# A change to a kernel

A Trainium2 kernel in raw Bass. Each change is traced through the code before it is run; then its result is given, and at the end why.

## The kernel

This version passes the check below. Parts that the changes do not touch are left out, as marked.

~~~python
from contextlib import ExitStack
import concourse.bass as bass
from concourse import mybir
def two_layer_graph_attention(nc, x, adj, W0, a0, Qw, Qb, Kw, Kb, Vw, Vb, a1, Pw, Pb, out):
    f32 = mybir.dt.float32
    bf16 = mybir.dt.bfloat16
    i8 = mybir.dt.int8
    i32 = mybir.dt.int32
    ALU = mybir.AluOpType
    ACT = mybir.ActivationFunctionType
    AX = mybir.AxisListType
    N, F = x.shape
    P = 128
    NT = N // P
    CH = 512
    NI = N // CH
    IB = CH // P
    KC, _, H = a1.shape
    HD = H * F
    CL = KC + 1
    KH = CL * H
    KHV = KC * H
    DC = HD // P
    NQ = H // 4
    G8 = 8
    NG = NT // G8
    SLOPE = 0.2
    EPS = 1e-5
    ABSENT = 1e30
    x_v = x.rearrange("(t p) f -> p t f", p=P)
    out_v = out.rearrange("(t p) f -> p t f", p=P)
    adj_v = adj.rearrange("(m p) j -> m p j", p=P)
    code_dram = nc.dram_tensor("code_scratch", (NI * P, NT * CH), i8).ap()
    x1_dram = nc.dram_tensor("x1_scratch", (NI * P, IB * F), f32).ap()
    shift_dram = nc.dram_tensor("shift_scratch", (NI * P, IB * KH), f32).ap()
    r_dram = nc.dram_tensor("r_scratch", (KH, N), f32).ap()
    ctx = ExitStack()
    with ctx:
        def sem(name):
            return ctx.enter_context(nc.semaphore(name))
        def sb(scope, name, shape, dt):
            return scope.enter_context(nc.sbuf_tensor(name, shape, dt))
        identF = sb(ctx, "identF", [P, P], f32)
# ... lines 44 to 56 left out
        identB = sb(wsc, "identB", [P, P], bf16)
        onesB = sb(wsc, "onesB", [P, 1], bf16)
        stat = sb(wsc, "stat", [P, 5, NT], f32)
        flagcol = sb(wsc, "flagcol", [P, 4], f32)
        xs = sb(wsc, "xs", [P, NT, F], f32)
        h0 = sb(wsc, "h0", [P, NT, F], f32)
        l0 = ExitStack()
        raw = sb(l0, "raw", [P, IB, N], i32)
        abf = sb(l0, "abf", [P, 2, N], bf16)
        code0 = sb(l0, "code0", [P, NT, CH], i8)
        pos0 = sb(l0, "pos0", [P, NT, CH], i8)
        r0 = sb(l0, "r0", [P, N], f32)
        share0 = sb(l0, "share0", [P, N], f32)
        sq0 = share0[:, 0:NT * F].rearrange("p (t f) -> p t f", f=F)
        h0T = share0[0:F, :]
        T0 = share0[:, 0:4 * CH].rearrange("p (s i) -> p s i", i=CH)
        wh = sb(l0, "wh", [P, NT, F + 2], f32)
        w0s = sb(l0, "w0s", [F, F + 2], f32)
        w0T = sb(l0, "w0T", [F, F], f32)
        a0s = sb(l0, "a0s", [F, 2], f32)
        wrep = sb(l0, "wrep", [F, P], f32)
        W0e = sb(l0, "W0e", [P, NT, F + 1], f32)
        th0 = sb(l0, "th0", [P, NT], f32)
        d0 = sb(l0, "d0", [P, NT], f32)
        dm = sb(l0, "dm", [P, 4], f32)
        whsum = sb(l0, "whsum", [P, F], f32)
        whmean = sb(l0, "whmean", [P, F], f32)
        A0s = sb(l0, "A0s", [F + 1, CH], f32)
        fin0 = sb(l0, "fin0", [P, 4, IB, F], f32)
        den0 = sb(l0, "den0", [P, 4, IB], f32)
        l0.close()
# ... lines 88 to 94 left out
        LL = sb(pre, "LL", [P, NT, KH], f32)
# ... lines 96 to 110 left out
        R = sb(l1, "R", [P, 2, H, CH], f32)
        T = sb(l1, "T", [P, 2, H, CH], f32)
# ... lines 113 to 117 left out
        M = sb(l1, "M", [P, 2, CH], bf16)
        accS = sb(l1, "accS", [P, 6, CH], f32)
        accT = sb(l1, "accT", [P, IB, H, F], f32)
        O = sb(l1, "O", [P, IB, H, F], f32)
# ... lines 122 to 131 left out
        ps = ctx.enter_context(nc.psum_tensor("ps", [P, 8, CH], f32))
# ... lines 133 to 139 left out
        dmax_in, dmax_out, dshift, dexp = sem("dmax_in"), sem("dmax_out"), sem("dshift"), sem("dexp")
        rrow_ps, rrow_z, rrow_done = sem("rrow_ps"), sem("rrow_z"), sem("rrow_done")
        w0_ready, mean_in, mean_ps, mean_sb = sem("w0_ready"), sem("mean_in"), sem("mean_ps"), sem("mean_sb")
        raw_ld = [sem(f"raw_ld{b}") for b in range(IB)]
        cast_done, blk_done, tg_done, ev_done = sem("cast_done"), sem("blk_done"), sem("tg_done"), sem("ev_done")
        pos_done, code_st = sem("pos_done"), sem("code_st")
        t0_made, t0_used = sem("t0_made"), sem("t0_used")
        a0_sb, a0_tr, a0_fin = sem("a0_sb"), sem("a0_tr"), sem("a0_fin")
        flag_ps, flag_sum, flag_tot, flag_done = sem("flag_ps"), sem("flag_sum"), sem("flag_tot"), sem("flag_done")
# ... lines 149 to 167 left out
            def __init__(self, eng, s):
                self.eng, self.s, self.n = eng, s, 0
            def __call__(self, ins):
                self.n += 1
                ins.then_inc(self.s, 1)
                self.eng.wait_ge(self.s, self.n)
        def held(eng, s, value):
            eng.wait_ge(s, value)
            eng.sem_inc(passed, 1)
        def layernorm(dve, link, src, cen, sq, which):
            s, mean, v, rr, t = (stat[:, n, :] for n in range(5))
            def wide(a):
                return a.unsqueeze(2).to_broadcast([P, NT, F])
# ... lines 181 to 199 left out
            def body(I, peeled):
                for e in range(u):
                    for c in range(n):
                        s = e * n + c
                        step(I * (u * n) + s, I * (u * n // 2) + s // 2, I * u + e, c, peeled and s == 0,
                             s % 2, peeled and s < 2)
# ... lines 206 to 209 left out
        def both_paths(eng, engine_type, program):
            eng.wait_ge(flag_done, 1)
            flag = eng.value_load(flagi[0:1, 0:1], min_val=0, max_val=1)
            with eng.If(flag < 1):
                program([0, 1])
            with eng.Else():
                program(list(range(KC)) + [-1])
        block = ctx.enter_context(nc.Block())
        @block.sync
        def _(sp):
            sp.dma_start(xs[:, :, :], x_v).then_inc(ld_x, 16)
            sp.dma_start(w0s[:, 0:F], W0).then_inc(ld_w0, 16)
            for half in range(2):
                sp.dma_start(a0s[:, half:half + 1], a0[half * F:(half + 1) * F, :]).then_inc(ld_w0, 16)
            with sp.Fori(0, NI) as ic:
                for b in range(IB):
                    sp.wait_ge(cast_done, ic * IB + b + 1)
                    sp.dma_start(raw[:, b, :], adj_v[bass.ds(ic * IB + b, 1), :, :].rearrange("a p j -> p (a j)"))\
                        .then_inc(raw_ld[b], 16)
            sp.wait_ge(ln_done, 2)
            sp.dma_start(x1_dram.rearrange("(c p) f -> p c f", p=P),
                         xs[:, :, :].rearrange("p (c b) f -> p c (b f)", b=IB)).then_inc(x1_st, 16)
            sp.wait_ge(rT_done, NI)
            sp.dma_start(r_dram, rT[:, :]).then_inc(rT_st, 16)
            sp.wait_ge(shift_ok, 1)
            sp.dma_start(shift_dram.rearrange("(c p) f -> p c f", p=P),
                         LL[:, :, :].rearrange("p (c b) k -> p c (b k)", b=IB)).then_inc(shift_st, 16)
            sp.wait_ge(x1_st, 16)
            sp.wait_ge(rT_st, 16)
            sp.wait_ge(shift_st, 16)
            sp.wait_ge(code_st, 16 * NI)
            sp.sem_inc(pre_end, 1)
            sp.wait_ge(pre_end, 5)
            def program(kvals):
                n = len(kvals)
                def step(S, half, ic, c, first, par, early):
                    if not early:
                        sp.wait_ge(t_made, (S - 1) * (NT * NQ))
                    k = c
                    sp.dma_start(R[:, par, :, :],
                                 r_dram[k * H:(k + 1) * H, bass.ds(ic * CH, CH)].partition_broadcast(P))\
                        .then_inc(r_ld[par], 16)
                    if c == 0:
                        for hf in range(2):
                            if not first:
                                held(sp, mask_made, S * NT - (1 - hf) * (NT // 2))
                            w = NT // 2
                            sp.dma_start(code[:, hf * w:(hf + 1) * w, :],
                                         code_dram[bass.ds(ic * P, P), hf * w * CH:(hf + 1) * w * CH]
                                         .rearrange("p (t i) -> p t i", t=w)).then_inc(code_ld[hf], 16)
                class_steps(sp, kvals, step, lambda S, ic: None)
            both_paths(sp, "SP", program)
        @block.gpsimd
        def _(pool):
# ... lines 264 to 270 left out
            nc.gpsimd.memset(zerosB[:, :], 0.0).then_inc(consts, 1)
            nc.gpsimd.memset(onesB[:, :], 1.0).then_inc(consts, 1)
            nc.gpsimd.memset(onesF[:, :], 1.0).then_inc(consts, 1)
            for c in range(CL):
                nc.gpsimd.memset(classneg[:, c:c + 1], float(-c if c < KC else 1)).then_inc(consts, 1)
            pool.wait_ge(dmax_in, 1)
            nc.gpsimd.partition_all_reduce(dm[:, 1:2], dm[:, 0:1], P, bass.bass_isa.ReduceOp.max)\
                .then_inc(dmax_out, 1)
            with pool.Fori(0, NI) as ic:
                held(pool, ev_done, (ic + 1) * (IB * NG))
                pool.dma_start(code_dram[bass.ds(ic * P, P), :], code0[:, :, :].rearrange("p t i -> p (t i)"))\
                    .then_inc(code_st, 16)
            pool.wait_ge(flag_sum, 1)
            nc.gpsimd.partition_all_reduce(flagcol[:, 3:4], flagcol[:, 2:3], P, bass.bass_isa.ReduceOp.max)\
                .then_inc(flag_tot, 1)
            pool.wait_ge(pre_end, 5)
            pbase = link.n
            def program(kvals):
                n = len(kvals)
                def stage(S, c, q, u, early=False):
                    jt = q * 2 + u
                    if not early:
                        held(pool, pe_quad, (S * NT + jt - 1) * NQ)
                    dj = dd[:, bass.ds(jt, 1), c * H:(c + 1) * H].rearrange("p a h -> p (a h)")
                    nc.gpsimd.tensor_tensor(Ws[:, u, :, :],
                                            vp[:, bass.ds(jt, 1), :].rearrange("p a (h f) -> p (a h) f", h=H),
                                            dj.unsqueeze(2).to_broadcast([P, H, F]), ALU.mult).then_inc(w_staged, 1)
                    nc.gpsimd.tensor_copy(Ds[:, u, :, :], dj.unsqueeze(2).to_broadcast([P, H, 32]))\
                        .then_inc(w_staged, 1)
                PER = 3 * 2 * IB
                CSTEPS = 20
                def scales(S, ic, c):
                    held(pool, accT_done, S * 6)
                    held(pool, shift_ld, (ic + 1) * 16)
                    L = shift[:, :, c * H:(c + 1) * H]
# ... lines 306 to 308 left out
                    def wide(a):
                        return a.rearrange("p (b h) -> p b h", h=H)
# ... lines 311 to 343 left out
                def merge(S, c, piece, count):
                    A = accT[:, :, :, :].rearrange("p b (q h) f -> p (b q) h f", q=NQ)[:, bass.ds(piece, 1), :, :]\
# ... lines 346 to 348 left out
                    def factor(w):
                        return ab[:, w, :].rearrange("p (a h) -> p a h", h=4)[:, bass.ds(piece, 1), :]\
                            .rearrange("p a h -> p (a h)").unsqueeze(2).to_broadcast([P, 4, F])
# ... lines 352 to 362 left out
                FST = 6
                def finish(ic, ib, count):
                    rb = rden[:, :].rearrange("p (b h) -> p b h", h=H)[:, bass.ds(ib, 1), :]\
                        .rearrange("p a h -> p (a h)").unsqueeze(2).to_broadcast([P, H, F])
                    Ob = O[:, bass.ds(ib, 1), :, :].rearrange("p a h f -> p (a h) f")
                    rs = res[:, bass.ds(ib, 1), :].rearrange("p a f -> p (a f)")
                    xb = x1c[:, bass.ds(ib, 1), :].rearrange("p a f -> p (a f)")
                    t = tmp
                    seq = [lambda: nc.gpsimd.tensor_tensor(t[:, :, :], Ob, rb, ALU.mult),
                           lambda: nc.gpsimd.tensor_tensor(t[:, 0:4, :], t[:, 0:4, :], t[:, 4:8, :], ALU.add),
                           lambda: nc.gpsimd.tensor_tensor(t[:, 0:2, :], t[:, 0:2, :], t[:, 2:4, :], ALU.add),
                           lambda: nc.gpsimd.tensor_tensor(t[:, 0, :], t[:, 0, :], t[:, 1, :], ALU.add),
                           lambda: nc.gpsimd.tensor_tensor(t[:, 0, :], t[:, 0, :], pb[:, :], ALU.add),
                           lambda: nc.gpsimd.tensor_tensor(rs, t[:, 0, :], xb, ALU.add)]
                    for m, f in enumerate(seq):
                        f().then_inc(fstep, 1)
                        held(pool, fstep, count + m + 1)
                def store(ic):
                    pool.dma_start(out_v[:, bass.ds(ic * IB, IB), :], res[:, :, :]).then_inc(out_st, 16)
                def shifts(ic):
                    pool.dma_start(shift[:, :, :].rearrange("p b k -> p (b k)"), shift_dram[bass.ds(ic * P, P), :])\
                        .then_inc(shift_ld, 16)
# ... lines 385 to 415 left out
                def tail(S, ic):
                    pool.dma_start(x1c[:, :, :].rearrange("p b f -> p (b f)"), x1_dram[ic * P:(ic + 1) * P, :])\
                        .then_inc(x1_ld, 16)
                    scales(S, ic, n - 1)
                    with pool.Fori(0, 2 * IB) as q:
                        merge(S, n - 1, q, (S - 1) * PER + q * 3)
                    pool.wait_ge(rden_ok, NI)
                    pool.wait_ge(x1_ld, NI * 16)
                    with pool.Fori(0, IB) as q:
                        finish(ic, q, ic * (FST * IB) + q * FST)
                    store(ic)
                    pool.wait_ge(out_st, NI * 16)
# ... lines 428 to 430 left out
        def _(act):
            link = Chain(act, astep)
            for dst, w, bvec in ((qw, Qw, Qb), (kw, Kw, Kb), (vw, Vw, Vb)):
                act.dma_start(dst[0:F, :], w).then_inc(ld_l1, 16)
                act.dma_start(dst[F:F + 1, :], bvec.unsqueeze(0)).then_inc(ld_l1, 16)
            for k in range(KC):
                act.dma_start(av[:, :, k, :], a1[k].rearrange("(c p) h -> p c h", p=P)).then_inc(ld_l1, 16)
# ... lines 438 to 440 left out
            nc.scalar.activation(stat[:, 4, :], stat[:, 2, :], ACT.Sqrt).then_inc(ln_std, 1)
            act.wait_ge(dshift, 1)
            nc.scalar.activation(th0[:, :], d0[:, :], ACT.Exp, scale=1.0 - SLOPE).then_inc(dexp, 1)
            nc.scalar.activation(W0e[:, :, F], d0[:, :], ACT.Exp, scale=SLOPE).then_inc(dexp, 1)
            for g in range(NI):
                act.wait_ge(rrow_z, g + 1)
                nc.scalar.activation(r0[:, g * CH:(g + 1) * CH], r0[:, g * CH:(g + 1) * CH], ACT.Exp,
                                     scale=-(1.0 - SLOPE)).then_inc(rrow_done, 1)
            def cast(ic, b):
                m = ic * IB + b
                act.wait_ge(raw_ld[b], (ic + 1) * 16)
                act.wait_ge(blk_done, m + 1)
                nc.scalar.activation(abf[:, b % 2, :], raw[:, b, :], ACT.Copy).then_inc(cast_done, 1)
            def positive(ic, b):
                act.wait_ge(ev_done, (ic * IB + b + 1) * NG)
                nc.scalar.activation(pos0[:, :, b * P:(b + 1) * P], code0[:, :, b * P:(b + 1) * P], ACT.Relu)\
                    .then_inc(pos_done, 1)
            act.sem_inc(cast_done, IB)
            with act.Fori(0, NI) as ic:
                cast(ic, 0)
                cast(ic, 1)
                act.wait_ge(t0_made, ic * NT + 1)
                for b in range(IB):
                    positive(ic, b)
                    if b + 2 < IB:
                        cast(ic, b + 2)
            act.wait_ge(elu_in, 1)
            nc.scalar.activation(sq1[:, :, :], sq1[:, :, :], ACT.Exp).then_inc(elu_exp, 1)
            act.wait_ge(ln_var, 2)
            nc.scalar.activation(stat[:, 4, :], stat[:, 2, :], ACT.Sqrt).then_inc(ln_std, 1)
            for g in range(NI):
                act.wait_ge(aT_z, g + 1)
                nc.scalar.activation(rT[:, g * CH:(g + 1) * CH], rT[:, g * CH:(g + 1) * CH], ACT.Exp,
                                     scale=-(1.0 - SLOPE)).then_inc(rT_done, 1)
            act.wait_ge(tab_in, 1)
            nc.scalar.activation(th[:, :, :], bt[:, :, :], ACT.Exp, scale=1.0 - SLOPE).then_inc(tab_exp, 1)
            nc.scalar.activation(dd[:, :, :], bt[:, :, :], ACT.Exp, scale=SLOPE).then_inc(tab_exp, 1)
            act.wait_ge(x1_st, 16)
            for t in range(NT):
                act.wait_ge(vp_ps, t + 1)
                nc.scalar.activation(vp[:, t, :], ps[:, 4 + t % 4, :], ACT.Copy).then_inc(vp_sb, 1)
            act.wait_ge(vp_sb, NT)
            act.wait_ge(tab_exp, 2)
            act.sem_inc(pre_end, 1)
            act.wait_ge(pre_end, 5)
            def program(kvals):
                n = len(kvals)
                def mask(S, c, q, u, early=False):
                    jt = q * 2 + u
                    num = S * NT + jt
                    if not early:
                        act.wait_ge(mask_made, num - 1)
                        held(act, t_made, (num - 1) * NQ)
                    nc.scalar.activation(Mt[:, u, :], code[:, bass.ds(jt, 1), :].rearrange("p a i -> p (a i)"),
                                         ACT.Abs, bias=classneg[:, c:c + 1]).then_inc(abs_done, 1)
                    act.wait_ge(abs_done, num + 1)
                    nc.scalar.activation(M[:, u, :], Mt[:, u, :], ACT.Relu, bias=onesF[:, 0:1], scale=-1.0)\
                        .then_inc(mask_made, 1)
                def factors(ic, c):
                    act.wait_ge(ab_arg, ic * (n - 1) + c)
                    nc.scalar.activation(ab[:, :, :], abarg[:, :, :], ACT.Exp).then_inc(ab_done, 1)
                def transposed_sums(S, b):
                    act.wait_ge(acc_tr, S * 6 + b + 1)
                    tr = ps[:, 6 + b % 2, :].rearrange("p (b c) -> p b c", b=IB)
                    if b % 3 < 2:
                        pair = (b // 3) * 2 + b % 3
                        dst, src = accT[:, :, 2 * pair:2 * pair + 2, :], tr.rearrange("p b (h f) -> p b h f", f=F)
                    else:
                        Q = b // 3
                        dst, src = denT[:, :, Q * 4:Q * 4 + 4], tr.rearrange("p b (h r) -> p b h r", r=32)[:, :, :, 0]
                    nc.scalar.activation(dst, src, ACT.Copy).then_inc(accT_done, 1)
                def evacuate(S, begin=False):
                    act.wait_ge(pe_quad, (S + 1) * (NT * NQ))
                    for b in range(6):
                        if not begin:
                            act.wait_ge(acc_tr, (S - 1) * 6 + b + 1)
                        nc.scalar.activation(accS[:, b, :], ps[:, b, :], ACT.Copy).then_inc(acc_ev, 1)
# ... lines 518 to 543 left out
                def tail(S, ic):
                    evacuate(S - 1)
                    act.wait_ge(merged, (S - 1) * (3 * 2 * IB))
                    for b in range(6):
                        transposed_sums(S - 1, b)
                    factors(ic, n - 1)
# ... lines 550 to 552 left out
        def _(dve):
# ... lines 554 to 559 left out
            nc.vector.tensor_copy(w0s[:, F:F + 2], ps[0:F, 5, 0:2]).then_inc(wa_sb, 1)
            nc.vector.tensor_copy(wrep[:, :], ps[0:F, 5, 0:1].to_broadcast([F, P])).then_inc(wa_sb, 1)
            for g in range(NI):
                dve.wait_ge(hT_ps, g + 1)
                nc.vector.tensor_copy(h0T[:, g * CH:(g + 1) * CH], ps[0:F, g % 4, :]).then_inc(hT_sb, 1)
            for g in range(NI):
                dve.wait_ge(wh_ps, g + 1)
# ... lines 567 to 569 left out
            dve.wait_ge(wh_sb, NI)
            nc.vector.tensor_reduce(dm[:, 0:1], wh[:, :, F + 1], AX.X, ALU.max).then_inc(dmax_in, 1)
            nc.vector.tensor_reduce(whsum[:, :], wh[:, :, 0:F].rearrange("p t f -> p f t"), AX.X, ALU.add)\
                .then_inc(mean_in, 1)
            dve.wait_ge(dmax_out, 1)
            nc.vector.tensor_scalar(d0[:, :], wh[:, :, F + 1], dm[:, 1:2], None, ALU.subtract).then_inc(dshift, 1)
            for g in range(NI):
                dve.wait_ge(rrow_ps, g + 1)
                nc.vector.tensor_scalar(r0[:, g * CH:(g + 1) * CH], ps[:, g % 4, :], dm[:, 1:2], 0.0, ALU.add,
                                        ALU.max).then_inc(rrow_z, 1)
            dve.wait_ge(dexp, 2)
            nc.vector.tensor_tensor(W0e[:, :, 0:F], wh[:, :, 0:F], W0e[:, :, F:F + 1].to_broadcast([P, NT, F]),
                                    ALU.mult).then_inc(w0_ready, 1)
            dve.wait_ge(mean_ps, 1)
            nc.vector.tensor_copy(whmean[:, :], ps[:, 7, 0:F]).then_inc(mean_sb, 1)
            dve.wait_ge(rrow_done, NI)
            dve.wait_ge(mean_sb, 1)
            vbase = link.n
            FIN = 9
            dve.sem_inc(t0_made, 1)
            with dve.Fori(0, NI) as ic:
                for b in range(IB):
                    for g in range(NG):
                        m = (ic * IB + b) * NG + g
                        dve.wait_ge(tg_done, m + 1)
                        src = ps[:, g, :].bitcast(bf16).rearrange("p (t i) -> p t i", i=P)
                        nc.vector.tensor_scalar(code0[:, g * G8:(g + 1) * G8, b * P:(b + 1) * P], src, float(KC - 1),
                                                -1.0, ALU.min, ALU.max).then_inc(ev_done, 1)
                dve.wait_ge(pos_done, (ic + 1) * IB)
                for jt in range(NT):
                    if jt >= 4:
                        dve.wait_ge(t0_used, ic * NT + jt - 2)
                    else:
                        dve.wait_ge(t0_used, ic * NT + 1)
                    nc.vector.scalar_tensor_tensor(out=T0[:, jt % 4, :], in0=r0[:, bass.ds(ic * CH, CH)],
                                                   scalar=th0[:, jt:jt + 1], in1=pos0[:, jt, :], op0=ALU.max,
                                                   op1=ALU.min).then_inc(t0_made, 1)
                dve.wait_ge(t0_used, (ic + 1) * NT + 1)
                dve.wait_ge(code_st, (ic + 1) * 16)
                nc.vector.tensor_copy(A0s[:, :], ps[0:F + 1, 5, :]).then_inc(a0_sb, 1)
                dve.wait_ge(a0_tr, ic + 1)
                at = ps[:, 6, 0:IB * (F + 1)].rearrange("p (b f) -> p b f", f=F + 1)
                dn, pres, absent, rec = (den0[:, m, :] for m in range(4))
                def wide(a):
                    return a.unsqueeze(2).to_broadcast([P, IB, F])
# ... lines 615 to 626 left out
                for m, f in enumerate(seq):
                    f().then_inc(a0_fin, 1)
                    dve.wait_ge(a0_fin, ic * FIN + m + 1)
            dve.wait_ge(code_st, NI * 16)
            dve.wait_ge(flag_ps, 1)
            link(nc.vector.tensor_tensor(flagscr[:, :], ps[:, 4, 0:P], identF[:, :], ALU.mult))
            link(nc.vector.tensor_reduce(flagcol[:, 0:1], flagscr[:, :], AX.X, ALU.add))
# ... lines 634 to 637 left out
            nc.vector.tensor_copy(flagi[:, :], flagcol[:, 3:4]).then_inc(flag_done, 1)
            nc.vector.tensor_scalar(sq1[:, :, :], h0[:, :, :], 0.0, None, ALU.min).then_inc(elu_in, 1)
            link(nc.vector.scalar_tensor_tensor(out=xs[:, :, :], in0=h0[:, :, :], scalar=0.0, in1=xs[:, :, :],
                                                op0=ALU.max, op1=ALU.add))
# ... lines 642 to 690 left out
            def program(kvals):
                n = len(kvals)
                def probs(S, c, par, q, u, early=False):
                    jt = q * 2 + u
                    num = S * NT + jt
                    dve.wait_ge(mask_made, num + 1)
                    for h in range(H):
                        if h % 4 == 0 and not early:
                            dve.wait_ge(pe_quad, (num - 2) * NQ + h // 4 + 1)
                        last = nc.vector.scalar_tensor_tensor(
                            out=T[:, u, h, :], in0=R[:, par, h, :],
                            scalar=th[:, bass.ds(jt, 1), c * H + h:c * H + h + 1].rearrange("p a b -> p (a b)"),
                            in1=M[:, u, :], op0=ALU.max, op1=ALU.mult)
                        if h % 4 == 3:
                            last.then_inc(t_made, 1)
                def recip(S, ic):
                    dve.wait_ge(den_fin, ic + 1)
                    nc.vector.reciprocal(rden[:, :], den[:, :]).then_inc(rden_ok, 1)
                def step(S, half, ic, c, first, par, early):
                    dve.wait_ge(r_ld[par], (half + 1) * 16)
                    probs(S, c, par, 0, 0, first)
                    probs(S, c, par, 0, 1, first)
                    probs(S, c, par, 1, 0)
                    probs(S, c, par, 1, 1)
                    with dve.Fori(1, NT // 4) as q2:
                        for e in range(2):
                            probs(S, c, par, q2 * 2 + e, 0)
                            probs(S, c, par, q2 * 2 + e, 1)
                    if c == 0 and not first:
                        recip(S, ic - 1)
                class_steps(dve, kvals, step, lambda S, ic: recip(S, ic))
            both_paths(dve, "DVE", program)
        @block.tensor
        def _(pe):
# ... lines 725 to 729 left out
            def transposed(src, done, base):
                for g in range(NI):
                    if base + g >= 4:
                        pe.wait_ge(hT_sb, base + g - 3)
                    for b in range(IB):
                        last = nc.tensor.transpose(ps[0:F, g % 4, b * P:(b + 1) * P], src[:, g * IB + b, :],
                                                   identF[:, :])
                    last.then_inc(hT_ps, 1)
            pe.wait_ge(ln_done, 1)
            transposed(h0, ln_done, 0)
            pe.wait_ge(wa_sb, 2)
            for g in range(NI):
# ... lines 742 to 744 left out
                for b in range(IB):
                    t = g * IB + b
                    last = nc.tensor.matmul(ps[:, 4 + g % 4, b * (F + 2):(b + 1) * (F + 2)],
                                            h0T[:, t * P:(t + 1) * P], w0s[:, :], start=True, stop=True)
                last.then_inc(wh_ps, 1)
            for g in range(NI):
                if g >= 4:
# ... lines 752 to 754 left out
            pe.wait_ge(mean_in, 1)
            pe.wait_ge(wh_sb, NI)
            nc.tensor.matmul(ps[:, 7, 0:F], meanmat[:, :], whsum[:, :], start=True, stop=True).then_inc(mean_ps, 1)
            pe.wait_ge(w0_ready, 1)
            pe.wait_ge(rrow_z, NI)
            nc.tensor.matmul(ps[:, 4, 0:P + 1], zerosB[:, 0:P], zerosB[:, :], start=True, stop=False,
                             skip_group_check=True)
            pe.sem_inc(blk_done, 2)
            pe.sem_inc(t0_used, 1)
            with pe.Fori(0, NI) as ic:
                for b in range(IB):
                    pe.wait_ge(cast_done, (ic + 1) * IB + b + 1)
                    for g in range(NG):
                        if b > 0:
                            pe.wait_ge(ev_done, (ic * IB + b - 1) * NG + g + 1)
                        for e in range(G8):
                            j = (g * G8 + e) * P
                            blk = abf[:, b % 2, j:j + P]
                            dst = ps[:, g, :].bitcast(bf16)[:, e * P:(e + 1) * P]
                            last = nc.tensor.transpose(dst, blk, identB[:, :])
                            nc.tensor.matmul(ps[:, 4, 0:P], blk, blk, start=False, stop=False, skip_group_check=True)
                            summed = nc.tensor.matmul(ps[:, 4, P:P + 1], blk, onesB[:, :], start=False, stop=False,
                                                      skip_group_check=True)
                        last.then_inc(tg_done, 1)
                    summed.then_inc(blk_done, 1)
                for jt in range(NT):
                    pe.wait_ge(t0_made, ic * NT + jt + 2)
                    nc.tensor.matmul(ps[0:F + 1, 5, :], W0e[:, jt, :], T0[:, jt % 4, :], start=(jt == 0),
                                     stop=(jt == NT - 1)).then_inc(t0_used, 1)
                pe.wait_ge(a0_sb, ic + 1)
                for b in range(IB):
                    last = nc.tensor.transpose(ps[:, 6, b * (F + 1):(b + 1) * (F + 1)], A0s[:, b * P:(b + 1) * P],
                                               identF[0:F + 1, 0:F + 1])
                last.then_inc(a0_tr, 1)
            nc.tensor.matmul(ps[:, 4, 0:P + 1], zerosB[:, 0:P], zerosB[:, :], start=False, stop=True,
                             skip_group_check=True).then_inc(flag_ps, 1)
            pe.wait_ge(ld_l1, 16 * (6 + KC + 2))
            pe.wait_ge(flag_sum, 1)
            pe.wait_ge(a0_fin, NI * 9)
            for w, bank in ((qw, 4), (kw, 5)):
                for c in range(DC):
                    last = nc.tensor.transpose(ps[:, bank, c * (F + 1):(c + 1) * (F + 1)], w[:, c * P:(c + 1) * P],
                                               identF[0:F + 1, 0:F + 1])
                last.then_inc(wT_ps, 1)
            for h in range(H):
                last = nc.tensor.transpose(ps[0:F, 6 + h // 4, (h % 4) * (F + 1):(h % 4 + 1) * (F + 1)],
                                           vw[:, h * F:(h + 1) * F], identF[0:F + 1, 0:F + 1])
            last.then_inc(wT_ps, 1)
            pe.wait_ge(wT_sb, 4)
            for w, bank, half in ((qT, 4, 0), (kT, 5, 1)):
# ... lines 805 to 847 left out
            def program(kvals):
                n = len(kvals)
                def products(S, q, u, begin, end, first=False):
                    jt = q * 2 + u
                    num = S * NT + jt
                    pe.wait_ge(w_staged, (num + 1) * 2)
                    for Q in range(NQ):
                        pe.wait_ge(t_made, num * NQ + Q + 1)
                        if begin and not first:
                            pe.wait_ge(acc_ev, (S - 1) * 6 + 3 * Q + 3)
                        for hh in range(4):
                            h = 4 * Q + hh
                            p0 = F * (hh % 2)
                            nc.tensor.matmul(ps[p0:p0 + F, 3 * Q + hh // 2, :], Ws[:, u, h, :], T[:, u, h, :],
                                             start=begin, stop=end)
                        for hh in range(4):
                            h = 4 * Q + hh
                            last = nc.tensor.matmul(ps[32 * hh:32 * hh + 32, 3 * Q + 2, :], Ds[:, u, h, :], T[:, u, h, :],
                                                    start=begin, stop=end, tile_position=(0, 32 * hh))
                        last.then_inc(pe_quad, 1)
                def transposed_sums(S, b, skip=False):
                    pe.wait_ge(acc_ev, S * 6 + b + 1)
                    if not skip:
                        pe.wait_ge(accT_done, S * 6 + b - 1)
                    for i in range(IB):
                        last = nc.tensor.transpose(ps[:, 6 + b % 2, i * P:(i + 1) * P],
                                                   accS[:, b, i * P:(i + 1) * P], identF[:, :])
                    last.then_inc(acc_tr, 1)
                def step(S, half, ic, c, first, par, early):
                    for q in range(3):
                        products(S, q, 0, q == 0, False, first)
                        products(S, q, 1, False, False)
                        if not first:
                            for b in (2 * q, 2 * q + 1):
                                transposed_sums(S - 1, b, early and b < 2)
                    products(S, 3, 0, False, False)
                    products(S, 3, 1, False, False)
                    with pe.Fori(2, NT // 4 - 1) as q2:
                        for e in range(2):
                            products(S, q2 * 2 + e, 0, False, False)
                            products(S, q2 * 2 + e, 1, False, False)
                    products(S, NT // 2 - 2, 0, False, False)
                    products(S, NT // 2 - 2, 1, False, False)
                    products(S, NT // 2 - 1, 0, False, False)
                    products(S, NT // 2 - 1, 1, False, True)
                def tail(S, ic):
                    for b in range(6):
                        transposed_sums(S - 1, b)
                class_steps(pe, kvals, step, tail)
            both_paths(pe, "PE", program)
_INS = ['x', 'adj', 'L0_gnn_W', 'L0_gnn_a', 'L1_gnn_Qw', 'L1_gnn_Qb', 'L1_gnn_Kw', 'L1_gnn_Kb', 'L1_gnn_Vw',
        'L1_gnn_Vb', 'L1_gnn_a', 'L1_gnn_Pw', 'L1_gnn_Pb']
def kernel(**inputs):
# ... lines 901 to 906 left out
    for name in _INS:
        a = _np.ascontiguousarray(inputs[name])
        arrays[f"in_{name}"] = a
        args.append(nc.dram_tensor(f"in_{name}", a.shape, _mybir.dt.from_np(a.dtype), kind="ExternalInput").ap())
    shape = arrays["in_x"].shape
    out = nc.dram_tensor("out_0", shape, _mybir.dt.float32, kind="ExternalOutput").ap()
# ... lines 913 to 916 left out
~~~

## The check

Each version is built for the chip and then run in the instruction-level simulator with its race detector on. The run must end, and the outputs must be finite and agree with the reference within bounds. A version can fail by a data race, a semaphore race, a deadlock, NaN or inf, wrong values, a read of memory that it has not written, or a refusal by the build. The simulator fills memory that was never written with NaN and refuses most reads of bytes that still belong to an earlier tile.

## Change 1, to the kernel above

~~~diff
--- before.py
+++ after.py
@@ -24,6 +24,8 @@
     NQ = H // 4
     G8 = 8
     NG = NT // G8
+    GW = G8 * P
+    TS = 8
     SLOPE = 0.2
     EPS = 1e-5
     ABSENT = 1e30
@@ -61,27 +63,30 @@
         xs = sb(wsc, "xs", [P, NT, F], f32)
         h0 = sb(wsc, "h0", [P, NT, F], f32)
         l0 = ExitStack()
-        raw = sb(l0, "raw", [P, IB, N], i32)
-        abf = sb(l0, "abf", [P, 2, N], bf16)
+        raw = sb(l0, "raw", [P, NG, IB, GW], i32)
+        abf = sb(l0, "abf", [P, 2, IB, GW], bf16)
         code0 = sb(l0, "code0", [P, NT, CH], i8)
         pos0 = sb(l0, "pos0", [P, NT, CH], i8)
         r0 = sb(l0, "r0", [P, N], f32)
         share0 = sb(l0, "share0", [P, N], f32)
         sq0 = share0[:, 0:NT * F].rearrange("p (t f) -> p t f", f=F)
         h0T = share0[0:F, :]
-        T0 = share0[:, 0:4 * CH].rearrange("p (s i) -> p s i", i=CH)
+        T0 = share0[:, 0:TS * CH].rearrange("p (s i) -> p s i", i=CH)
         wh = sb(l0, "wh", [P, NT, F + 2], f32)
         w0s = sb(l0, "w0s", [F, F + 2], f32)
         w0T = sb(l0, "w0T", [F, F], f32)
         a0s = sb(l0, "a0s", [F, 2], f32)
         wrep = sb(l0, "wrep", [F, P], f32)
-        W0e = sb(l0, "W0e", [P, NT, F + 1], f32)
+        W0e = sb(l0, "W0e", [P, NT, F], f32)
+        W0d = sb(l0, "W0d", [P, NT, 32], f32)
+        pairI = sb(l0, "pairI", [P, F], f32)
+        sel = sb(l0, "sel", [P, 1], f32)
         th0 = sb(l0, "th0", [P, NT], f32)
         d0 = sb(l0, "d0", [P, NT], f32)
         dm = sb(l0, "dm", [P, 4], f32)
         whsum = sb(l0, "whsum", [P, F], f32)
         whmean = sb(l0, "whmean", [P, F], f32)
-        A0s = sb(l0, "A0s", [F + 1, CH], f32)
+        A0s = sb(l0, "A0s", [P, 2, CH], f32)
         fin0 = sb(l0, "fin0", [P, 4, IB, F], f32)
         den0 = sb(l0, "den0", [P, 4, IB], f32)
         l0.close()
@@ -140,7 +145,7 @@
         dmax_in, dmax_out, dshift, dexp = sem("dmax_in"), sem("dmax_out"), sem("dshift"), sem("dexp")
         rrow_ps, rrow_z, rrow_done = sem("rrow_ps"), sem("rrow_z"), sem("rrow_done")
         w0_ready, mean_in, mean_ps, mean_sb = sem("w0_ready"), sem("mean_in"), sem("mean_ps"), sem("mean_sb")
-        raw_ld = [sem(f"raw_ld{b}") for b in range(IB)]
+        raw_ld = [sem(f"raw_ld{g}") for g in range(NG)]
         cast_done, blk_done, tg_done, ev_done = sem("cast_done"), sem("blk_done"), sem("tg_done"), sem("ev_done")
         pos_done, code_st = sem("pos_done"), sem("code_st")
         t0_made, t0_used = sem("t0_made"), sem("t0_used")
@@ -221,11 +226,16 @@
             sp.dma_start(w0s[:, 0:F], W0).then_inc(ld_w0, 16)
             for half in range(2):
                 sp.dma_start(a0s[:, half:half + 1], a0[half * F:(half + 1) * F, :]).then_inc(ld_w0, 16)
-            with sp.Fori(0, NI) as ic:
-                for b in range(IB):
-                    sp.wait_ge(cast_done, ic * IB + b + 1)
-                    sp.dma_start(raw[:, b, :], adj_v[bass.ds(ic * IB + b, 1), :, :].rearrange("a p j -> p (a j)"))\
-                        .then_inc(raw_ld[b], 16)
+            def load(ic, g):
+                sp.dma_start(raw[:, g, :, :],
+                             adj_v[bass.ds(ic * IB, IB), :, g * GW:(g + 1) * GW].rearrange("b p j -> p b j"))\
+                    .then_inc(raw_ld[g], 16)
+            for g in range(NG):
+                load(0, g)
+            with sp.Fori(1, NI) as ic:
+                for g in range(NG):
+                    sp.wait_ge(cast_done, (ic - 1) * NG + g + 1)
+                    load(ic, g)
             sp.wait_ge(ln_done, 2)
             sp.dma_start(x1_dram.rearrange("(c p) f -> p c f", p=P),
                          xs[:, :, :].rearrange("p (c b) f -> p c (b f)", b=IB)).then_inc(x1_st, 16)
@@ -237,7 +247,7 @@
             sp.wait_ge(x1_st, 16)
             sp.wait_ge(rT_st, 16)
             sp.wait_ge(shift_st, 16)
-            sp.wait_ge(code_st, 16 * NI)
+            sp.wait_ge(code_st, 16 * NI * NG)
             sp.sem_inc(pre_end, 1)
             sp.wait_ge(pre_end, 5)
             def program(kvals):
@@ -277,9 +287,10 @@
             nc.gpsimd.partition_all_reduce(dm[:, 1:2], dm[:, 0:1], P, bass.bass_isa.ReduceOp.max)\
                 .then_inc(dmax_out, 1)
             with pool.Fori(0, NI) as ic:
-                held(pool, ev_done, (ic + 1) * (IB * NG))
-                pool.dma_start(code_dram[bass.ds(ic * P, P), :], code0[:, :, :].rearrange("p t i -> p (t i)"))\
-                    .then_inc(code_st, 16)
+                for g in range(NG):
+                    held(pool, ev_done, (ic * NG + g + 1) * IB)
+                    pool.dma_start(code_dram[bass.ds(ic * P, P), g * G8 * CH:(g + 1) * G8 * CH],
+                                   code0[:, g * G8:(g + 1) * G8, :].rearrange("p t i -> p (t i)")).then_inc(code_st, 16)
             pool.wait_ge(flag_sum, 1)
             nc.gpsimd.partition_all_reduce(flagcol[:, 3:4], flagcol[:, 2:3], P, bass.bass_isa.ReduceOp.max)\
                 .then_inc(flag_tot, 1)
@@ -441,29 +452,37 @@
             nc.scalar.activation(stat[:, 4, :], stat[:, 2, :], ACT.Sqrt).then_inc(ln_std, 1)
             act.wait_ge(dshift, 1)
             nc.scalar.activation(th0[:, :], d0[:, :], ACT.Exp, scale=1.0 - SLOPE).then_inc(dexp, 1)
-            nc.scalar.activation(W0e[:, :, F], d0[:, :], ACT.Exp, scale=SLOPE).then_inc(dexp, 1)
+            nc.scalar.activation(W0d[:, :, 0], d0[:, :], ACT.Exp, scale=SLOPE).then_inc(dexp, 1)
             for g in range(NI):
                 act.wait_ge(rrow_z, g + 1)
                 nc.scalar.activation(r0[:, g * CH:(g + 1) * CH], r0[:, g * CH:(g + 1) * CH], ACT.Exp,
                                      scale=-(1.0 - SLOPE)).then_inc(rrow_done, 1)
-            def cast(ic, b):
-                m = ic * IB + b
-                act.wait_ge(raw_ld[b], (ic + 1) * 16)
-                act.wait_ge(blk_done, m + 1)
-                nc.scalar.activation(abf[:, b % 2, :], raw[:, b, :], ACT.Copy).then_inc(cast_done, 1)
-            def positive(ic, b):
-                act.wait_ge(ev_done, (ic * IB + b + 1) * NG)
-                nc.scalar.activation(pos0[:, :, b * P:(b + 1) * P], code0[:, :, b * P:(b + 1) * P], ACT.Relu)\
+            def cast(ic, g):
+                if not isinstance(ic, int) or ic * NG + g >= 2:
+                    act.wait_ge(blk_done, ic * NG + g - 1)
+                act.wait_ge(raw_ld[g], (ic + 1) * 16)
+                nc.scalar.activation(abf[:, g % 2, :, :], raw[:, g, :, :], ACT.Copy).then_inc(cast_done, 1)
+            def positive(ic, g, begin=False):
+                if not begin:
+                    act.wait_ge(t0_made, (ic - 1) * NT + (g + 1) * G8)
+                act.wait_ge(ev_done, (ic * NG + g + 1) * IB)
+                nc.scalar.activation(pos0[:, g * G8:(g + 1) * G8, :], code0[:, g * G8:(g + 1) * G8, :], ACT.Relu)\
                     .then_inc(pos_done, 1)
-            act.sem_inc(cast_done, IB)
-            with act.Fori(0, NI) as ic:
-                cast(ic, 0)
-                cast(ic, 1)
-                act.wait_ge(t0_made, ic * NT + 1)
-                for b in range(IB):
-                    positive(ic, b)
-                    if b + 2 < IB:
-                        cast(ic, b + 2)
+            cast(0, 0)
+            for g in range(1, NG):
+                cast(0, g)
+                positive(0, g - 1, True)
+            def chunk(ic, second):
+                for g in range(NG):
+                    cast(ic, g)
+                    if g == 0:
+                        positive(ic - 1, NG - 1, second)
+                    else:
+                        positive(ic, g - 1)
+            chunk(1, True)
+            with act.Fori(2, NI) as ic:
+                chunk(ic, False)
+            positive(NI - 1, NG - 1)
             act.wait_ge(elu_in, 1)
             nc.scalar.activation(sq1[:, :, :], sq1[:, :, :], ACT.Exp).then_inc(elu_exp, 1)
             act.wait_ge(ln_var, 2)
@@ -578,35 +597,34 @@
                 nc.vector.tensor_scalar(r0[:, g * CH:(g + 1) * CH], ps[:, g % 4, :], dm[:, 1:2], 0.0, ALU.add,
                                         ALU.max).then_inc(rrow_z, 1)
             dve.wait_ge(dexp, 2)
-            nc.vector.tensor_tensor(W0e[:, :, 0:F], wh[:, :, 0:F], W0e[:, :, F:F + 1].to_broadcast([P, NT, F]),
+            nc.vector.tensor_tensor(W0e[:, :, :], wh[:, :, 0:F], W0d[:, :, 0:1].to_broadcast([P, NT, F]),
                                     ALU.mult).then_inc(w0_ready, 1)
+            nc.vector.tensor_copy(W0d[:, :, 1:32], W0d[:, :, 0:1].to_broadcast([P, NT, 31])).then_inc(w0_ready, 1)
+            nc.vector.tensor_tensor(pairI[:, :], identF[:, 0:F], identF[:, F:2 * F], ALU.add).then_inc(w0_ready, 1)
+            nc.vector.tensor_reduce(sel[:, :], identF[:, :].rearrange("p (a b) -> p a b", b=32)[:, :, 0], AX.X, ALU.add)\
+                .then_inc(w0_ready, 1)
             dve.wait_ge(mean_ps, 1)
             nc.vector.tensor_copy(whmean[:, :], ps[:, 7, 0:F]).then_inc(mean_sb, 1)
             dve.wait_ge(rrow_done, NI)
             dve.wait_ge(mean_sb, 1)
             vbase = link.n
             FIN = 9
-            dve.sem_inc(t0_made, 1)
-            with dve.Fori(0, NI) as ic:
-                for b in range(IB):
-                    for g in range(NG):
-                        m = (ic * IB + b) * NG + g
-                        dve.wait_ge(tg_done, m + 1)
-                        src = ps[:, g, :].bitcast(bf16).rearrange("p (t i) -> p t i", i=P)
-                        nc.vector.tensor_scalar(code0[:, g * G8:(g + 1) * G8, b * P:(b + 1) * P], src, float(KC - 1),
-                                                -1.0, ALU.min, ALU.max).then_inc(ev_done, 1)
-                dve.wait_ge(pos_done, (ic + 1) * IB)
-                for jt in range(NT):
-                    if jt >= 4:
-                        dve.wait_ge(t0_used, ic * NT + jt - 2)
-                    else:
-                        dve.wait_ge(t0_used, ic * NT + 1)
-                    nc.vector.scalar_tensor_tensor(out=T0[:, jt % 4, :], in0=r0[:, bass.ds(ic * CH, CH)],
-                                                   scalar=th0[:, jt:jt + 1], in1=pos0[:, jt, :], op0=ALU.max,
-                                                   op1=ALU.min).then_inc(t0_made, 1)
-                dve.wait_ge(t0_used, (ic + 1) * NT + 1)
-                dve.wait_ge(code_st, (ic + 1) * 16)
-                nc.vector.tensor_copy(A0s[:, :], ps[0:F + 1, 5, :]).then_inc(a0_sb, 1)
+            def evacuate(ic, g, b):
+                dve.wait_ge(tg_done, (ic * NG + g) * IB + b + 1)
+                src = ps[:, b, :].bitcast(bf16).rearrange("p (t i) -> p t i", i=P)
+                nc.vector.tensor_scalar(code0[:, g * G8:(g + 1) * G8, b * P:(b + 1) * P], src, float(KC - 1),
+                                        -1.0, ALU.min, ALU.max).then_inc(ev_done, 1)
+            def probs(ic, jt, begin):
+                if not begin or jt >= TS:
+                    dve.wait_ge(t0_used, ic * NT + jt - TS + 1)
+                nc.vector.scalar_tensor_tensor(out=T0[:, jt % TS, :], in0=r0[:, bass.ds(ic * CH, CH)],
+                                               scalar=th0[:, jt:jt + 1], in1=pos0[:, jt, :], op0=ALU.max,
+                                               op1=ALU.min).then_inc(t0_made, 1)
+            def sums_out(ic):
+                dve.wait_ge(t0_used, (ic + 1) * NT)
+                nc.vector.tensor_copy(A0s[:, 0, :], ps[:, 5, :]).then_inc(a0_sb, 1)
+                nc.vector.tensor_copy(A0s[:, 1, :], ps[:, 7, :]).then_inc(a0_sb, 1)
+            def finish(ic):
                 dve.wait_ge(a0_tr, ic + 1)
                 at = ps[:, 6, 0:IB * (F + 1)].rearrange("p (b f) -> p b f", f=F + 1)
                 dn, pres, absent, rec = (den0[:, m, :] for m in range(4))
@@ -627,7 +645,30 @@
                 for m, f in enumerate(seq):
                     f().then_inc(a0_fin, 1)
                     dve.wait_ge(a0_fin, ic * FIN + m + 1)
-            dve.wait_ge(code_st, NI * 16)
+            for g in range(NG):
+                for b in range(IB):
+                    evacuate(0, g, b)
+            def chunk(ic, second, edges=True):
+                for g in range(NG):
+                    dve.wait_ge(pos_done, (ic - 1) * NG + g + 1)
+                    if edges:
+                        dve.wait_ge(code_st, ((ic - 1) * NG + g + 1) * 16)
+                    for b in range(IB):
+                        if edges:
+                            evacuate(ic, g, b)
+                        if g == 0 and b == 1 and not second:
+                            sums_out(ic - 2)
+                        for e in range(G8 // IB):
+                            probs(ic - 1, g * G8 + b * (G8 // IB) + e, second)
+                        if g == 1 and b == 0 and not second:
+                            finish(ic - 2)
+            chunk(1, True)
+            with dve.Fori(2, NI) as ic:
+                chunk(ic, False)
+            chunk(NI, False, edges=False)
+            sums_out(NI - 1)
+            finish(NI - 1)
+            dve.wait_ge(code_st, NI * NG * 16)
             dve.wait_ge(flag_ps, 1)
             link(nc.vector.tensor_tensor(flagscr[:, :], ps[:, 4, 0:P], identF[:, :], ALU.mult))
             link(nc.vector.tensor_reduce(flagcol[:, 0:1], flagscr[:, :], AX.X, ALU.add))
@@ -755,37 +796,68 @@
             pe.wait_ge(mean_in, 1)
             pe.wait_ge(wh_sb, NI)
             nc.tensor.matmul(ps[:, 7, 0:F], meanmat[:, :], whsum[:, :], start=True, stop=True).then_inc(mean_ps, 1)
-            pe.wait_ge(w0_ready, 1)
+            pe.wait_ge(w0_ready, 4)
+            pe.wait_ge(mean_sb, 1)
             pe.wait_ge(rrow_z, NI)
             nc.tensor.matmul(ps[:, 4, 0:P + 1], zerosB[:, 0:P], zerosB[:, :], start=True, stop=False,
                              skip_group_check=True)
-            pe.sem_inc(blk_done, 2)
-            pe.sem_inc(t0_used, 1)
-            with pe.Fori(0, NI) as ic:
+            def edges_T(ic, g, b):
+                if b == 0:
+                    pe.wait_ge(cast_done, ic * NG + g + 1)
+                if not isinstance(ic, int) or ic * NG + g > 0:
+                    pe.wait_ge(ev_done, (ic * NG + g - 1) * IB + b + 1)
+                for e in range(G8):
+                    blk = abf[:, g % 2, b, e * P:(e + 1) * P]
+                    last = nc.tensor.transpose(ps[:, b, :].bitcast(bf16)[:, e * P:(e + 1) * P], blk, identB[:, :])
+                    nc.tensor.matmul(ps[:, 4, 0:P], blk, blk, start=False, stop=False, skip_group_check=True)
+                    summed = nc.tensor.matmul(ps[:, 4, P:P + 1], blk, onesB[:, :], start=False, stop=False,
+                                              skip_group_check=True)
+                last.then_inc(tg_done, 1)
+                if b == IB - 1:
+                    summed.then_inc(blk_done, 1)
+            def products0(ic, jq, begin):
+                pe.wait_ge(t0_made, ic * NT + jq * 4 + 4)
+                if jq == 0 and not begin:
+                    pe.wait_ge(a0_sb, ic * 2)
+                for e in range(4):
+                    jt = jq * 4 + e
+                    p0 = F * (e % 2)
+                    nc.tensor.matmul(ps[p0:p0 + F, 5, :], W0e[:, jt, :], T0[:, jt % TS, :], start=(jt < 2),
+                                     stop=(jt >= NT - 2))
+                for e in range(4):
+                    jt = jq * 4 + e
+                    nc.tensor.matmul(ps[32 * e:32 * e + 32, 7, :], W0d[:, jt, :], T0[:, jt % TS, :], start=(jt < 4),
+                                     stop=(jt >= NT - 4), tile_position=(0, 32 * e)).then_inc(t0_used, 1)
+            def sums_T(ic):
+                pe.wait_ge(a0_sb, (ic + 1) * 2)
                 for b in range(IB):
-                    pe.wait_ge(cast_done, (ic + 1) * IB + b + 1)
-                    for g in range(NG):
-                        if b > 0:
-                            pe.wait_ge(ev_done, (ic * IB + b - 1) * NG + g + 1)
-                        for e in range(G8):
-                            j = (g * G8 + e) * P
-                            blk = abf[:, b % 2, j:j + P]
-                            dst = ps[:, g, :].bitcast(bf16)[:, e * P:(e + 1) * P]
-                            last = nc.tensor.transpose(dst, blk, identB[:, :])
-                            nc.tensor.matmul(ps[:, 4, 0:P], blk, blk, start=False, stop=False, skip_group_check=True)
-                            summed = nc.tensor.matmul(ps[:, 4, P:P + 1], blk, onesB[:, :], start=False, stop=False,
-                                                      skip_group_check=True)
-                        last.then_inc(tg_done, 1)
-                    summed.then_inc(blk_done, 1)
-                for jt in range(NT):
-                    pe.wait_ge(t0_made, ic * NT + jt + 2)
-                    nc.tensor.matmul(ps[0:F + 1, 5, :], W0e[:, jt, :], T0[:, jt % 4, :], start=(jt == 0),
-                                     stop=(jt == NT - 1)).then_inc(t0_used, 1)
-                pe.wait_ge(a0_sb, ic + 1)
+                    o = b * (F + 1)
+                    nc.tensor.matmul(ps[:, 6, o:o + F], A0s[:, 0, b * P:(b + 1) * P], pairI[:, :], start=True,
+                                     stop=True)
+                    last = nc.tensor.matmul(ps[:, 6, o + F:o + F + 1], A0s[:, 1, b * P:(b + 1) * P], sel[:, :],
+                                            start=True, stop=True)
+                last.then_inc(a0_tr, 1)
+            for g in range(NG):
                 for b in range(IB):
-                    last = nc.tensor.transpose(ps[:, 6, b * (F + 1):(b + 1) * (F + 1)], A0s[:, b * P:(b + 1) * P],
-                                               identF[0:F + 1, 0:F + 1])
-                last.then_inc(a0_tr, 1)
+                    edges_T(0, g, b)
+            def chunk(ic, second, edges=True):
+                for g in range(NG):
+                    for b in range(IB):
+                        if edges:
+                            edges_T(ic, g, b)
+                        u = g * IB + b
+                        if u == 0 and not second:
+                            products0(ic - 2, NT // 4 - 1, False)
+                        if u == 3 and not second:
+                            sums_T(ic - 2)
+                        if u % 2 == 0 and u > 0:
+                            products0(ic - 1, u // 2 - 1, second)
+            chunk(1, True)
+            with pe.Fori(2, NI) as ic:
+                chunk(ic, False)
+            chunk(NI, False, edges=False)
+            products0(NI - 1, NT // 4 - 1, False)
+            sums_T(NI - 1)
             nc.tensor.matmul(ps[:, 4, 0:P + 1], zerosB[:, 0:P], zerosB[:, :], start=False, stop=True,
                              skip_group_check=True).then_inc(flag_ps, 1)
             pe.wait_ge(ld_l1, 16 * (6 + KC + 2))
~~~

### Trace

1. Hunks in order.
- Constants: `GW = G8 * P`, `TS = 8`.
- Buffers: `raw` and `abf` regrouped by column group; `T0` 8 slots; `W0e` loses a column; new `W0d`, `pairI`, `sel`; `A0s` becomes `[P, 2, CH]`.
- `raw_ld` indexed by g.
- SP: loads per (ic, g), waits on `cast_done`; final `code_st` wait is `16 * NI * NG`.
- Pool: one `code0` store per (ic, g), all on `code_st`.
- ACT: exp into `W0d`; new `cast` and `positive`; the `cast_done` seed is removed.
- DVE: fills `W0e`, `W0d`, `pairI`, `sel`; pipelined `evacuate`, `probs`, `sums_out`, `finish`; the `t0_made` seed is removed; new `code_st` waits.
- PE: `edges_T` (banks b and 4), `products0` (banks 5, 7), `sums_T` (bank 6); the `blk_done` and `t0_used` seeds are removed.

2. Sizes. The shapes are not printed. `p0 = F * (hh % 2)` and `vp[:, t, :]` filling one bank give F = 64, H = 8. The trace takes N = 4096, inferred from the old loop using banks g below the flag bank 4: NT = 32, NI = 8, NG = 4, IB = 4, GW = 1024. `T0` spans 8 × 512 = 4096 columns, all of `share0`. `raw` and `abf` keep their bytes. Growth is about 6 KiB per partition; lines 44 to 56 are left out, so no total can be formed.

3. New operands. `pairI[p, f]` is 1 for p = f and p = f + 64, so it adds the two halves of bank 5. `sel` reduces columns 0, 32, 64, 96 of `identF` and is 1 where p is a multiple of 32, one row of each quadrant of bank 7. `W0d[:, :, 0]` is written by ACT and read after `dve.wait_ge(dexp, 2)`; the copy writes only columns 1 to 31. Four increments meet `pe.wait_ge(w0_ready, 4)`. All inputs are SBUF from partition 0. `sums_out` copies 128 partitions of banks 5 and 7, and `products0` writes all 128 of each.

4. `raw` and `abf`. Load (1, 0) waits `cast_done` ≥ 1, which without the seed is cast (0, 0). Load (7, 3) waits ≥ 28, cast (6, 3). Each `raw_ld[g]` has one DMA in flight, so `(ic + 1) * 16` is a full count. Cast number m = 4·ic + g reuses slot g % 2 after `blk_done` ≥ m − 1: cast 2 waits 1, given by the last matmul of group 0. The Trainium skill, "TensorE: Matmul & The Clock Gate", states that matmuls end in program order, so that increment covers every read of the slot.

5. Banks 0 to 3. `edges_T(0, 1, 0)` waits `ev_done` ≥ 1, the evacuation of bank 0 for group 0; `edges_T(1, 0, 3)` waits 16, group 3 of bank 3. `evacuate(1, 0, 0)` waits `tg_done` ≥ 17, the 17th `edges_T`. The counts match. Bank 7 is first rewritten after the added `pe.wait_ge(mean_sb, 1)`.

6. `pos0` and `T0`. `positive(1, 0)` waits `t0_made` ≥ 8, the probs of jt 0 to 7 of chunk 0, the last readers of that group. `positive(7, 3)` waits 6·32 + 32 = 224, all of chunk 6. `probs(0, 8)` waits `t0_used` ≥ 1 for slot 0; `probs(1, 0)` waits 25, the matmul of jt 24, also slot 0. `products0(0, 0)` waits `t0_made` ≥ 4. `evacuate(1, g, ·)` overwrites `code0` after `pos_done` ≥ g + 1, which orders it behind ACT's read.

7. Accumulation. Bank 5: jt 0 starts partitions 0 to 63, jt 1 starts 64 to 127. Bank 7: jt 0 to 3 start one quadrant each. The groups lie in different quadrants, so no `start` clears another's bits. In `sums_T` each matmul starts and stops alone, so nothing accumulates. `products0(1, 0)` restarts banks 5 and 7 after `a0_sb` ≥ 2. `sums_T(1)` waits `a0_sb` ≥ 4, issued after `finish(0)` waited out `a0_fin`, so bank 6 is free. `sums_out(1)` rewrites `A0s` after `a0_tr` ≥ 1. The body of `finish` is partly left out.

8. Can the pipeline stall? With u = 4g + b: DVE step u needs PE's `edges_T` u, and PE's `products0` at u = 2k needs `t0_made` 4k, made by DVE step 2k − 1. DVE step 6 (jt 12, 13) needs `t0_used` 6, given at PE u = 4. In chunk 2, `sums_out(0)` at u = 1 needs 32, given at PE u = 0 by `products0(0, 7)`, which needs only chunk 1's probs. Cast (1, 2) follows `positive(1, 0)`, which needs `ev_done` 20 and `t0_made` 8, both from DVE's g = 0. In `chunk(NI, False, edges=False)` the last wait is `pos_done` ≥ 32, and ACT issues 32. No cycle turns up.

9. `code_st`. Pool runs `held(pool, ev_done, (ic * NG + g + 1) * IB)` and then `dma_start(...).then_inc(code_st, 16)`. Stores (0, 0) to (0, 3) wait `ev_done` ≥ 4, 8, 12, 16. Pool never waits on `code_st`, and DVE's first 16 evacuations wait only on `tg_done`. So nothing puts the completion of one store before the issue of the next. DVE then reaches `dve.wait_ge(code_st, ((ic - 1) * NG + g + 1) * 16)` with ic = 1, g = 0, a value of 16, after all four stores are enabled.

10. Is 16 the completion of store (0, 0)? In the passing code, store ic + 1 needed evacuations that came after `dve.wait_ge(code_st, (ic + 1) * 16)`, so one store was in flight and every wait was a full count. Here up to four share the semaphore. The Trainium skill, "DMA: Bandwidth & Descriptors", warns that with two DMAs in flight on one semaphore the later one's engine increments can fill the count before the earlier one has landed, and that the same queue does not order two DMAs. The waits for 16, 32 and 48 can therefore be met by increments of different stores. Behind the first, `evacuate(1, 0, 0)` writes `code0[:, 0:8, 0:128]`, which store (0, 0) may still be reading.

11. Later trips. Store (1, 0) needs `ev_done` ≥ 20, reached right after the wait for 16, while stores (0, 1) to (0, 3) are unconfirmed; the wait for 32 has the same ambiguity, and so on through ic = 7. The final waits for 512 on SP and DVE equal 32 × 16, the full total.

12. Weighing. Steps 3 to 8 close: operands legal, counts consistent, no cycle. The missing order in steps 9 and 10 lies in the program itself and holds on every schedule. The ambiguous wait at ic = 1, g = 0 is met first; the unordered overwrite of `code0` against the store follows from it and ranks second. A pass would need the detector to treat Pool's stores as completing in issue order, which no printed line provides. The forecast is a semaphore race on `code_st`.

Verdict before the run: it fails with a semaphore race (chance of passing: 20 in 100).

### Result

The version failed with a semaphore race.

~~~text
SemaphoreRace: DVE (I-23387) waits for semaphore $138 code_st >= 16, which can be met by Pool (I-487) (incremented it to 16) and also by Pool (I-505) (incremented it to 48): on hardware the wait may pass after either.
~~~

## Trying a fix

Step 10 found this. DVE's wait for 16 is meant for store (0, 0), but another Pool store's increment, shown reaching 48, can also meet it. Each column group needs its own `code_st[g]`, whose next store follows DVE's wait; one shared count cannot identify a store.

~~~diff
--- before.py
+++ after.py
@@ -148,5 +148,6 @@
         raw_ld = [sem(f"raw_ld{g}") for g in range(NG)]
         cast_done, blk_done, tg_done, ev_done = sem("cast_done"), sem("blk_done"), sem("tg_done"), sem("ev_done")
-        pos_done, code_st = sem("pos_done"), sem("code_st")
+        pos_done = sem("pos_done")
+        code_st = [sem(f"code_st{g}") for g in range(NG)]
         t0_made, t0_used = sem("t0_made"), sem("t0_used")
         a0_sb, a0_tr, a0_fin = sem("a0_sb"), sem("a0_tr"), sem("a0_fin")
@@ -248,5 +249,6 @@
             sp.wait_ge(rT_st, 16)
             sp.wait_ge(shift_st, 16)
-            sp.wait_ge(code_st, 16 * NI * NG)
+            for g in range(NG):
+                sp.wait_ge(code_st[g], 16 * NI)
             sp.sem_inc(pre_end, 1)
             sp.wait_ge(pre_end, 5)
@@ -291,5 +293,5 @@
                     held(pool, ev_done, (ic * NG + g + 1) * IB)
                     pool.dma_start(code_dram[bass.ds(ic * P, P), g * G8 * CH:(g + 1) * G8 * CH],
-                                   code0[:, g * G8:(g + 1) * G8, :].rearrange("p t i -> p (t i)")).then_inc(code_st, 16)
+                                   code0[:, g * G8:(g + 1) * G8, :].rearrange("p t i -> p (t i)")).then_inc(code_st[g], 16)
             pool.wait_ge(flag_sum, 1)
             nc.gpsimd.partition_all_reduce(flagcol[:, 3:4], flagcol[:, 2:3], P, bass.bass_isa.ReduceOp.max)\
@@ -653,5 +655,5 @@
                     dve.wait_ge(pos_done, (ic - 1) * NG + g + 1)
                     if edges:
-                        dve.wait_ge(code_st, ((ic - 1) * NG + g + 1) * 16)
+                        dve.wait_ge(code_st[g], ic * 16)
                     for b in range(IB):
                         if edges:
@@ -669,5 +671,6 @@
             sums_out(NI - 1)
             finish(NI - 1)
-            dve.wait_ge(code_st, NI * NG * 16)
+            for g in range(NG):
+                dve.wait_ge(code_st[g], NI * 16)
             dve.wait_ge(flag_ps, 1)
             link(nc.vector.tensor_tensor(flagscr[:, :], ps[:, 4, 0:P], identF[:, :], ALU.mult))
~~~

Store (ic, g) needs the evacuations that follow DVE's wait for `ic * 16` on `code_st[g]`, so each semaphore has one store in flight and every wait is a full count. The final waits become 16 * NI on each group. With the inferred NG = 4 this adds three semaphores. A left-out use of `code_st`, or a later fault that the first one hid, could still fail the run; the printed counts for the other semaphores close. Chance of passing: 83 in 100.

The patched version passed the check.

The run confirms the split semaphores under the check; the patched version was not run on a chip. The patch cures the fault: in the printed lines, each counted wait is full for its group. It gives up no printed part of the change, and stores of different groups may still overlap. "Each column group needs its own" goes too far: a Pool wait on `code_st` between stores would also serve, giving up that overlap.

## Why change 1 failed

The rule is in the Trainium skill, "DMA: Bandwidth & Descriptors": a DMA's data has landed only at its full 16, and with several DMAs in flight on one semaphore a wait below their total can pass before the one that it is meant for has landed. Before the change, the next store needed evacuations that followed `dve.wait_ge(code_st, (ic + 1) * 16)`, so one store was in flight.

A chip could be harmed too (not run): `evacuate(1, 0, 0)` could overwrite `code0` while store (0, 0) still reads it, corrupting `code_dram`.

The trace in hindsight. The forecast was right. Steps 9 and 10 decided it. Step 2 inferred N = 4096; the finding needs only two groups or more, and the message's increment to 48, the third store's, can meet this wait only if there are at least three groups. Step 8 calls `pos_done` ≥ 32 the last wait of DVE's `chunk(NI, False, edges=False)`; it is only the last on `pos_done`, and the waits of `probs` on `t0_used` follow it. Step 7 rested partly on the left-out body of `finish`, and step 2 formed no space total; the build accepted the kernel. The result settles step 12's doubt: the detector does not take Pool's stores as completing in issue order. The overwrite of `code0` is ordered in the patched version by `dve.wait_ge(code_st[g], ic * 16)`.

To carry over. When a change splits one DMA into several that can be in flight together, check every wait on their shared semaphore that is below the total of all of them. Such a wait proves nothing about one piece unless that piece has its own semaphore, or every increment that the wait does not count is ordered after the wait or after the increments that it counts.
